# Transformer decoder layer: self-attention, cross-attention and mixture of experts

A Trainium2 kernel in raw Bass, and a series of changes to it. Each change is traced through the code, then its result is given.

The kernel runs three layer norms, rotary self-attention over 16 score units, cross-attention over 8 more, and a gated mixture of 8 routed and 2 shared experts for 1024 tokens. Each engine has its own hand-written instruction stream: PE does matmuls and transposes, ACT exponentials and copies out of PSUM, DVE statistics, softmax shifts and sums, and Pool masks, reciprocal roots and weight remainders. PSUM banks 6 and 7 are shared by 52 short-lived results listed in `MISC`: entry i uses bank 6 + i % 2, PE claims entries in list order, and `misc_full` and `misc_free` count writes and releases per bank. Rotary products go to `t12`, their sums to alternating halves of `qkr`, and `t12` later serves as `OT` for the attention output. All ordering between engines comes from explicit semaphore counts, with `wait_ge` placed before the dependent instruction.

## The inputs

The reference program's inputs, by name, type and shape:

~~~text
x: float32 [16, 64, 128]
ctx_768: float32 [16, 64, 96]
L0_attn_Wq: float32 [128, 128]
L0_attn_bq: float32 [128]
L0_attn_Wk: float32 [128, 128]
L0_attn_bk: float32 [128]
L0_attn_Wv: float32 [128, 128]
L0_attn_bv: float32 [128]
L0_attn_Wo: float32 [128, 128]
L0_attn_bo: float32 [128]
L0_xattn_Wq: float32 [128, 512]
L0_xattn_Wk: float32 [96, 512]
L0_xattn_Wv: float32 [96, 512]
L0_xattn_Wo: float32 [512, 128]
L0_xattn_bo: float32 [128]
L0_ffn_gate_w: float32 [128, 8]
L0_ffn_exp_gate: float32 [8, 128, 176]
L0_ffn_exp_up: float32 [8, 128, 176]
L0_ffn_exp_down: float32 [8, 176, 128]
L0_ffn_sh_gate: float32 [2, 128, 176]
L0_ffn_sh_up: float32 [2, 128, 176]
L0_ffn_sh_down: float32 [2, 176, 128]
~~~

## The kernel

This version passes the check below. Parts that the changes do not touch are left out, as marked.

~~~python
from contextlib import ExitStack
import numpy as np
import concourse.bass as bass
from concourse import mybir
P = 128
B, S, D = 16, 64, 128
T = B * S
NT = T // P
HALF = T // 2
TPH = NT // 2
BPH = B // 2
H1, D1 = 16, 8
G, HG = 4, 4
H2, D2 = 8, 64
HP = H2 // 2
DC = 96
E, F, NSH = 8, 176, 2
FT = (E + NSH) * F
KT = -(-FT // P)
RT = E * F // P
assert RT * P == E * F
EPS = 1e-5
SCALE1, SCALE2 = D1 ** -0.5, D2 ** -0.5
NU1, NU = 16, 24
BLK = 8
WLO = 32
ORDER = list(range(RT, KT)) + list(range(RT)) + list(range(RT)) + list(range(RT, KT))
MISC = (["ln1_0", "q_0", "k_0", "ln1_1", "q_1", "k_1", "v_0", "cv_0", "cv_1", "q_2", "k_2", "v_1",
         "q_3", "k_3", "cv_2", "cv_3", "wo_0", "ln2_0", "kx_4"]
        + [f"xq_0_{i}" for i in range(HP)] + ["kx_5", "kx_6", "wo_1", "kx_7", "ln2_1", "cv_4", "cv_5"]
        + [f"xq_1_{i}" for i in range(HP)] + ["cv_6", "xwo_0", "cv_7", "xwo_1", "xwo_2"]
        + [f"xwo_{p}" for p in range(3, 6)] + ["ln3_0", "xwo_6", "gate_0", "xwo_7"]
        + ["wt_0", "ln3_1", "gate_1", "wt_1", "y_0", "y_1"])
LN = ["ln1_0", "ln1_1", "ln2_0", "ln2_1", "ln3_0", "ln3_1"]
def decoder_layer(nc, x, ctxT, attn_w, attn_b, bias_rows, xw_q, xw_k, xw_v, xw_o, gate_w, w_gate, w_up,
                  w_down, consts, rope, selector, out):
    f32, f16, i32 = mybir.dt.float32, mybir.dt.float16, mybir.dt.int32
    ALU, ACT, AX = mybir.AluOpType, mybir.ActivationFunctionType, mybir.AxisListType
    ctx = ExitStack()
    with ctx:
        def sb(name, shape, dt=f32):
            return ctx.enter_context(nc.sbuf_tensor(name, shape, dt))
        def sem(name):
            return ctx.enter_context(nc.semaphore(name))
# ... lines 45 to 57 left out
        CH = H2 * D2
# ... lines 59 to 76 left out
        QT = 4 * S
        t12 = sb("t12", [D, 2 * HALF])
        OT = t12
# ... lines 80 to 83 left out
        VM = sb("VM", [P, 2, NT, G, 2, 32])
# ... lines 85 to 88 left out
        NE = 4
# ... lines 90 to 94 left out
        NPT = 6
        PT = sb("PT", [P, NPT, BLK * S])
# ... lines 97 to 122 left out
        bank = [ctx.enter_context(nc.psum_tensor(f"bank{i}", [P, 512], f32)) for i in range(8)]
# ... lines 124 to 144 left out
        kx_full, kx_free = sem("kx_full"), sem("kx_free")
        xn_ready = sem("xn_ready")
        var_ready = sem("var_ready")
        rstd_ready = sem("rstd_ready")
        xnT_hi = sem("xnT_hi")
        rot_ready = sem("rot_ready")
        q0_masked = sem("q0_masked")
        q_masked = sem("q_masked")
        k_masked = sem("k_masked")
        vm_ready = sem("vm_ready")
        s_full = sem("s_full")
        s_sub = sem("s_sub")
        e_ready = sem("e_ready")
# ... lines 158 to 178 left out
        stored = sem("stored")
        def misc(name):
            i = MISC.index(name)
            return i % 2, i // 2
        def misc_claim(pe, name):
            b, n = misc(name)
            if n:
                pe.wait_ge(misc_free[b], n)
            return bank[6 + b], misc_full[b]
        def misc_read(eng, name):
            b, n = misc(name)
            eng.wait_ge(misc_full[b], n + 1)
            return bank[6 + b], misc_free[b]
        def routed_before(u):
            return sum(k < RT for k in ORDER[:u])
        def rows(k):
            return min(P, FT - k * P)
        CHUNKS = []
        for src, dst in ((w_gate, wg_sb), (w_up, wu_sb)):
            CHUNKS += [(src[:, c:min(c + CH, FT)], dst, D, slice(c, min(c + CH, FT))) for c in range(0, FT, CH)]
        for k in range(0, KT - 1, CH // D):
            n = min(CH // D, KT - 1 - k)
            CHUNKS.append((w_down[k * P:(k + n) * P].rearrange("(k p) d -> p k d", p=P), wd_sb, P,
                           slice(k * D, (k + n) * D)))
        CHUNK_AT = [3, 4, 5, 6, 10, 11, 12, 13, 14, 20, 21, 22, 23]
        assert len(CHUNK_AT) == len(CHUNKS) + 1
        last = FT - (KT - 1) * P
        CHUNKS.append((w_down[(KT - 1) * P:FT], wd_sb, last, slice((KT - 1) * D, KT * D)))
        def landed(eng, c):
            eng.wait_ge(chunk_in[c % 2], 16 * (c // 2 + 1))
        block = ctx.enter_context(nc.Block())
        @block.sync
        def _(sp):
            def load(name, dst, src):
                sp.dma_start(dst, src).then_inc(ld[name], 16)
            def load_x(hf):
                sp.dma_start(x_sb[:, hf * TPH:(hf + 1) * TPH, :],
                             x[hf * HALF:(hf + 1) * HALF].rearrange("(n p) d -> p n d", p=P)).then_inc(ld[f"x{hf}"], 16)
            load_x(0)
            load("xk", xwk_sb[0:DC, :], xw_k)
# ... lines 219 to 241 left out
        def _(pool):
            def rest(dst, src, k):
                pool.wait_ge(aw_hi, k)
                nc.gpsimd.tensor_tensor(dst[1], src, dst[0], ALU.subtract).then_inc(aw_lo, 1)
            def inverse_std(k):
                pool.wait_ge(var_ready, k + 1)
                if k >= 2:
                    pool.wait_ge(xn_ready, k - 1)
                nc.gpsimd.tensor_scalar(ve[:, k % 2, :], mv[:, k % 2, :, 1], EPS, None, ALU.add).then_inc(pool_c, 1)
                pool.wait_ge(pool_c, k + 2)
                nc.gpsimd.tensor_tensor(rstd[:, k % 2, :], ve[:, k % 2, :], minus_half[:],
                                        ALU.pow).then_inc(rstd_ready, 1)
            def rotated(quad):
                for name in "qk":
                    b, n = misc(f"{name}_{quad}")
                    pool.wait_ge(misc_free[b], n + 1)
                if quad == 2:
                    pool.wait_ge(q0_masked, G)
                else:
                    pool.wait_ge(q_masked, quad - 2)
                t = t12[:, :].rearrange("p (k i t) -> p k i t", k=2, i=2)
                nc.gpsimd.tensor_tensor(qkr[:, quad % 2 * HALF:(quad % 2 + 1) * HALF].rearrange(
                    "p (k t) -> p k t", k=2), t[:, :, 0, :], t[:, :, 1, :], ALU.add).then_inc(rot_ready, 1)
            def mask_q(quad):
                pool.wait_ge(rot_ready, quad + 1)
                nc.gpsimd.tensor_tensor(qG[:, :, quad * QT:(quad + 1) * QT],
                                        qr[:, quad % 2, :].unsqueeze(1).broadcast_to([D, G, QT]),
                                        mask_g.unsqueeze(2).broadcast_to([D, G, QT]), ALU.mult).then_inc(q_masked, 1)
            def mask_k(quad):
                pool.wait_ge(rot_ready, quad + 1)
                nc.gpsimd.tensor_tensor(
                    kM[:, 4 * quad:4 * quad + 4],
                    kr[:, quad % 2, :].rearrange("p (b t) -> p b t", t=S).unsqueeze(2).broadcast_to([D, 4, HG, S]),
                    mask_h4.unsqueeze(1).unsqueeze(3).broadcast_to([D, 4, HG, S]), ALU.mult).then_inc(k_masked, 1)
            def split_chunk(c):
                _, dst, r, cols = CHUNKS[c]
                pool.wait_ge(chunk_hi, c + 1)
                nc.gpsimd.tensor_tensor(dst[0:r, 1, cols], stage[c % 2][0:r, 0:cols.stop - cols.start],
                                        dst[0:r, 0, cols], ALU.subtract).then_inc(chunk_lo, 1)
            def split_h(u):
                r = rows(ORDER[u])
                pool.wait_ge(h_hi, u + 1)
                nc.gpsimd.tensor_tensor(hs[0:r, u % 2, 1, :], hh[0:r, u % 2, :], hs[0:r, u % 2, 0, :],
                                        ALU.subtract).then_inc(h_lo, 1)
            def divide(u):
                pool.wait_ge(r_ready, u - NU1 + 1)
                v = ex[:, u % NE, :].rearrange("p (c t) -> p c t", t=S)
                nc.gpsimd.tensor_tensor(v, v, rs[:, u % NE, :].unsqueeze(2).broadcast_to([P, BLK, S]),
                                        ALU.mult).then_inc(p_ready, 1)
            def x2_bias(hf):
                b, n = misc(f"wo_{hf}")
                pool.wait_ge(misc_free[b], n + 1)
                tl = slice(hf * TPH, (hf + 1) * TPH)
                nc.gpsimd.tensor_tensor(x2b_sb[:, tl, :], x2_sb[:, tl, :],
                                        rows_sb[:, 1:2, :].broadcast_to([P, TPH, D]), ALU.add).then_inc(xb_ready, 1)
            nc.gpsimd.memset(minus_half[:], -0.5).then_inc(pool_c, 1)
            pool.wait_ge(pool_c, 1)
            inverse_std(0)
            rest([attn_w_sb[:, i].rearrange("p k d -> p (k d)") for i in range(2)], attn_raw, 1)
            inverse_std(1)
            rest([xwq_sb[:, i] for i in range(2)], xwq_raw, 2)
            nc.gpsimd.memset(VM[:], 0.0).then_inc(zeroed, 1)
            nc.gpsimd.memset(wT[:], 0.0).then_inc(zeroed, 1)
            pool.wait_ge(ld["rows"], 16)
            pool.wait_ge(xn_ready, 2)
            nc.gpsimd.tensor_tensor(xb_sb[:], x_sb[:], rows_sb[:, 0:1, :].broadcast_to([P, NT, D]),
                                    ALU.add).then_inc(xb_ready, 1)
            nc.gpsimd.memset(PTx[:], 0.0).then_inc(zeroed, 1)
            mask_q(1)
            rotated(2)
            mask_q(2)
            mask_k(2)
            for c in range(3):
                split_chunk(c)
            rotated(3)
            mask_q(3)
            mask_k(3)
            for c in range(3, 8):
                split_chunk(c)
            inverse_std(2)
            split_chunk(8)
            x2_bias(0)
            for u in range(NU1, NU):
                divide(u)
                if u == 17:
                    inverse_std(3)
                if u == 19:
                    x2_bias(1)
                if u == 23:
                    inverse_std(4)
                if 20 <= u <= 23:
                    split_chunk(u - 11)
            for u in range(2 * KT - 2):
                split_h(u)
                if u == 0:
                    inverse_std(5)
        @block.scalar
        def _(act):
            def copy_kx(i):
                hp, hf = i % HP, i // HP
                if hf == 0:
                    act.wait_ge(kx_full, i + 1)
                    ps, free = kxbank(i), kx_free
                else:
                    ps, free = misc_read(act, f"kx_{i}")
                if i == 0:
                    act.wait_ge(ld["cst"], 16)
                src = ps[:, :].rearrange("p (b t) -> p b t", t=S)
                for j in range(2):
                    ins = nc.scalar.activation(kxM[:, hp, hf * BPH:(hf + 1) * BPH, j, :], src, ACT.Copy,
                                               scale=mask_h2[:, j:j + 1])
                ins.then_inc(free, 1)
# ... lines 354 to 360 left out
            def copy_xnT(stage, hf):
                ps, _ = misc_read(act, f"ln{stage}_{hf}")
                nc.scalar.copy(xnT[:, 0, hf * HALF:(hf + 1) * HALF], ps[:, :]).then_inc(xnT_hi, 1)
            def copy_v(hf):
                if hf == 0:
                    act.wait_ge(zeroed, 1)
                ps, free = misc_read(act, f"v_{hf}")
                for b2 in range(2):
                    for h2 in range(2):
                        src = ps[b2 * S:(b2 + 1) * S, :].rearrange("p (n a h d) -> p n a h d", a=2, h=2, d=D1)[:, :, :, h2, :]
                        dst = VM[h2 * S:(h2 + 1) * S, b2, hf * TPH:(hf + 1) * TPH].rearrange(
                            "p n g a c -> p (n g) a c")
                        for a in range(2):
                            col = (2 * a + h2) * D1
                            ins = nc.scalar.copy(dst[:, :, a, col:col + D1], src[:, :, a, :])
                ins.then_inc(free, 1)
            def mask_q0():
                act.wait_ge(rot_ready, 1)
                act.wait_ge(aw_lo, 2)
                for g in range(G):
                    nc.scalar.activation(qG[:, g, 0:QT], qr[:, 0, :], ACT.Copy,
                                         scale=mask_g[:, g:g + 1]).then_inc(q0_masked, 1)
            def exponentials(u):
                act.wait_ge(s_sub, u + 1)
                if u >= NE:
                    act.wait_ge(t_full, u - NE + 1)
                nc.scalar.activation(ex[:, u % NE, :], sh[:, u % 2, :], ACT.Exp,
                                     scale=SCALE1 if u < NU1 else SCALE2).then_inc(e_ready, 1)
            def copy_t(u):
                act.wait_ge(t_full, u + 1)
                if u < NU1:
                    if u >= NPT:
                        act.wait_ge(pv_full, (u - NPT) // 4 + 1)
                    nc.scalar.copy(PT[:, u % NPT, :], tbank(u)[:, :]).then_inc(t_copied, 1)
                else:
                    if u == NU1:
                        act.wait_ge(zeroed, 3)
                    if u >= NU1 + 2:
                        act.wait_ge(pv_full, 4 + u - 2 - NU1 + 1)
                    src = tbank(u)[:, :].rearrange("p (c s) -> p c s", s=S)
                    for j in range(2):
                        r = slice(j * S, (j + 1) * S)
                        ins = nc.scalar.copy(PTx[r, u % 2, :, j, :], src[r])
                    ins.then_inc(t_copied, 1)
            def copy_cv(p):
                ps, free = misc_read(act, f"cv_{p}")
                for b2 in range(2):
                    for h2 in range(2):
                        src = ps[b2 * S:(b2 + 1) * S, :].rearrange("p (n h d) -> p n h d", h=2, d=D2)[:, :, h2, :]
                        ins = nc.scalar.copy(Vx[h2 * S:(h2 + 1) * S, 2 * p + b2, :, :], src)
                ins.then_inc(free, 1)
            def bias_ot(quad):
                act.wait_ge(pv_copied, quad + 1)
                o = OT[:, quad * QT:(quad + 1) * QT]
                nc.scalar.activation(o, o, ACT.Identity, bias=attn_b_sb[:, 4:5]).then_inc(ot_ready, 1)
            def copy_xq(hf):
                act.wait_ge(s_full, NU1 if hf else NU1 // 2)
                for hp in range(HP):
                    ps, free = misc_read(act, f"xq_{hf}_{hp}")
                    nc.scalar.copy(qx[:, hp, hf * HALF:(hf + 1) * HALF], ps[:, :]).then_inc(free, 1)
            def copy_otx(p):
                act.wait_ge(pv_full, 4 + p + 1)
                if p >= 2:
                    b, n = misc(f"xwo_{p - 2}")
                    act.wait_ge(misc_full[b], n + 1)
                nc.scalar.copy(OTx[:, p % 2, :, :].rearrange("p k s -> p (k s)"), pvb[:, :]).then_inc(pv_copied, 1)
# ... lines 427 to 443 left out
            def copy_yT(hf):
                act.wait_ge(down_done, KT * (hf + 1))
                if hf:
                    b, n = misc("y_0")
# ... lines 448 to 452 left out
            split_weights(attn_w_sb[:, 0].rearrange("p k d -> p (k d)"), attn_raw, "aw")
            copy_xnT(1, 0)
            split_weights(xwq_sb[:, 0], xwq_raw, "xq")
            copy_kx(0)
            copy_kx(1)
            copy_xnT(1, 1)
            mask_q0()
            copy_kx(2)
            for j in range(NU + 4):
                if j == 16:
                    copy_t(14)
                    copy_t(15)
                if j == 18:
                    copy_t(16)
                if j == 19:
                    copy_xnT(2, 1)
                if j < NU:
                    exponentials(j)
                if j == 17:
                    bias_ot(3)
                if j == 0:
                    copy_v(0)
                if j in (1, 2):
                    copy_cv(j - 1)
                if j in (9, 12):
                    bias_ot(j // 3 - 3)
                if j == 16:
                    bias_ot(2)
                if 2 <= j < NU + 2 and not 16 <= j <= 19:
                    copy_t(j - 2)
                if j == 3:
                    copy_kx(3)
                if j == 4:
                    copy_v(1)
                if j in (9, 12):
                    copy_cv(j // 3 - 1)
                if j == 14:
                    copy_xnT(2, 0)
                if j == 15:
                    copy_kx(4)
                    copy_xq(0)
                if j == 16:
                    copy_kx(5)
                if j == 17:
                    copy_kx(6)
                if j == 18:
                    copy_kx(7)
                if j == 19:
                    copy_t(17)
                if j == 25:
                    copy_xnT(3, 0)
                if j - 3 >= NU1 and j - 3 < NU:
                    copy_otx(j - 3 - NU1)
                if j == 19:
                    copy_cv(4)
                    copy_cv(5)
                    copy_xq(1)
                    copy_cv(6)
                if j == 20:
                    copy_cv(7)
                if j == 27:
# ... lines 514 to 529 left out
        def _(dve):
            chain = [0]
            def link(ins):
                chain[0] += 1
                ins.then_inc(dve_c, 1)
                dve.wait_ge(dve_c, chain[0])
            def statistics(k, src):
                hf = k % 2
                for n in range(TPH):
                    ins = nc.vector.bn_stats(st[:, n, :], src[:, hf * TPH + n, :])
                link(ins)
                for n in range(TPH):
                    ins = nc.vector.bn_aggr(mv[:, hf, n, :], st[:, n, :])
                ins.then_inc(var_ready, 1)
                dve.wait_ge(var_ready, k + 1)
            def normalise(k, src):
                hf = k % 2
                dve.wait_ge(rstd_ready, k + 1)
                if k >= 2:
                    b, n = misc(LN[k - 2])
                    dve.wait_ge(misc_full[b], n + 1)
                for n in range(TPH):
                    ins = nc.vector.tensor_scalar(xn_sb[:, hf, n, :], src[:, hf * TPH + n, :], mv[:, hf, n, 0:1],
                                                  rstd[:, hf, n:n + 1], ALU.subtract, ALU.mult)
                ins.then_inc(xn_ready, 1)
            def rest_xnT(k):
                tok = slice(k % 2 * HALF, (k % 2 + 1) * HALF)
                ps, free = misc_read(dve, LN[k])
                dve.wait_ge(xnT_hi, k + 1)
                nc.vector.tensor_tensor(xnT[:, 1, tok], ps[:, :], xnT[:, 0, tok], ALU.subtract).then_inc(free, 1)
            def rotate(quad):
                if quad == 0:
                    dve.wait_ge(ld["rope"], 16)
                    dve.wait_ge(ld["ab"], 16)
                if quad >= 1:
                    dve.wait_ge(rot_ready, quad)
                for k, name in enumerate("qk"):
                    ps, free = misc_read(dve, f"{name}_{quad}")
                    for i in range(2):
                        ins = nc.vector.scalar_tensor_tensor(
                            t12[:, (2 * k + i) * QT:(2 * k + i + 1) * QT].rearrange("p (b s) -> p b s", s=S),
                            ps[:, i * QT:(i + 1) * QT].rearrange("p (b s) -> p b s", s=S),
                            attn_b_sb[:, 2 * k + i:2 * k + i + 1],
                            rope_sb[:, i:i + 1, :].broadcast_to([D, 4, S]), ALU.add, ALU.mult)
                    ins.then_inc(free, 1)
                if quad >= 2:
                    return
                for name in "qk":
                    b, n = misc(f"{name}_{quad}")
                    dve.wait_ge(misc_free[b], n + 1)
                t = t12[:, :].rearrange("p (k i t) -> p k i t", k=2, i=2)
                nc.vector.tensor_tensor(qkr[:, quad % 2 * HALF:(quad % 2 + 1) * HALF].rearrange(
                    "p (k t) -> p k t", k=2), t[:, :, 0, :], t[:, :, 1, :], ALU.add).then_inc(rot_ready, 1)
                dve.wait_ge(rot_ready, quad + 1)
            def mask_k(quad):
                if quad == 0:
                    dve.wait_ge(ld["cst"], 16)
                for i in range(HG):
                    ins = nc.vector.tensor_scalar(kM[:, 4 * quad:4 * quad + 4, i, :],
                                                  kr[:, quad % 2, :].rearrange("p (b t) -> p b t", t=S),
                                                  mask_h4[:, i:i + 1], None, ALU.mult)
                ins.then_inc(k_masked, 1)
                dve.wait_ge(k_masked, quad + 1)
            def shift(u):
                dve.wait_ge(s_full, u + 1)
                v = sbank(u)[:, :].rearrange("p (c t) -> p c t", t=S)
                link(nc.vector.reduce_max(mx[:, u % 2, :], v, AX.X))
                if u >= 2:
                    dve.wait_ge(e_ready, u - 1)
                nc.vector.tensor_tensor(sh[:, u % 2, :].rearrange("p (c t) -> p c t", t=S), v,
                                        mx[:, u % 2, :].unsqueeze(2).broadcast_to([P, BLK, S]),
                                        ALU.subtract).then_inc(s_sub, 1)
            def sums(u):
                dve.wait_ge(e_ready, u + 1)
                if u >= NU1 + NE:
                    dve.wait_ge(p_ready, u - NU1 - NE + 1)
                link(nc.vector.reduce_sum(ls[:, u % NE, :], ex[:, u % NE, :].rearrange("p (c t) -> p c t", t=S), AX.X))
                nc.vector.reciprocal(rs[:, u % NE, :], ls[:, u % NE, :]).then_inc(r_ready, 1)
            def divide_ot(quad):
                dve.wait_ge(pv_full, quad + 1)
                link(nc.vector.reciprocal(rsum[:], pvb[:, QT:2 * QT]))
                if quad == 0:
                    dve.wait_ge(rot_ready, 4)
                nc.vector.tensor_tensor(OT[:, quad * QT:(quad + 1) * QT], pvb[:, 0:QT], rsum[:],
                                        ALU.mult).then_inc(pv_copied, 1)
                dve.wait_ge(pv_copied, quad + 1)
            def add_x2(hf):
# ... lines 617 to 619 left out
                nc.vector.tensor_tensor(x2_sb[:, tl, :].rearrange("p n d -> p (n d)"), ps[:, :],
                                        xb_sb[:, tl, :].rearrange("p n d -> p (n d)"), ALU.add).then_inc(free, 1)
                b, n = misc(f"wo_{hf}")
                dve.wait_ge(misc_free[b], n + 1)
            def add_x3(p):
                if p in (0, TPH):
                    dve.wait_ge(xb_ready, 2 + p // TPH)
                ps, free = misc_read(dve, f"xwo_{p}")
                nc.vector.tensor_tensor(x3_sb[:, p, :], ps[:, 0:D], x2b_sb[:, p, :], ALU.add).then_inc(free, 1)
                if p % TPH == TPH - 1:
                    b, n = misc(f"xwo_{p}")
                    dve.wait_ge(misc_free[b], n + 1)
                    b, n = misc(f"xwo_{p - 1}")
                    dve.wait_ge(misc_free[b], n + 1)
            def route_shift(hf):
                ps, free = misc_read(dve, f"gate_{hf}")
                link(nc.vector.tensor_copy(lg[:].rearrange("p n e -> p (n e)"), ps[:, 0:TPH * E]))
                nc.vector.reduce_max(lm[:], ps[:, 0:TPH * E].rearrange("p (n e) -> p n e", e=E), AX.X).then_inc(free, 1)
                b, n = misc(f"gate_{hf}")
                dve.wait_ge(misc_free[b], n + 1)
                if hf:
                    dve.wait_ge(lex_ready, hf)
                nc.vector.tensor_tensor(lsft[:], lg[:], lm[:].unsqueeze(2).broadcast_to([P, TPH, E]),
                                        ALU.subtract).then_inc(lsft_ready, 1)
            def route_compare():
                other = lg[:].unsqueeze(2).broadcast_to([P, TPH, E, E])
                own = lg[:].unsqueeze(3).broadcast_to([P, TPH, E, E])
                nc.vector.tensor_tensor(gt, other, own, ALU.is_gt)
                link(nc.vector.tensor_tensor(eq, other, own, ALU.is_equal))
            def route_rank():
                eqf = eq.rearrange("p n e f -> p n (e f)")
                link(nc.vector.tensor_tensor(eqf, eqf, tri.unsqueeze(1).broadcast_to([P, TPH, E * E]), ALU.mult))
                link(nc.vector.tensor_tensor(gt, gt, eq, ALU.add))
                link(nc.vector.reduce_sum(rank[:], gt, AX.X))
            def route_weights(hf):
# ... lines 655 to 661 left out
                nc.vector.tensor_tensor(wte[:], wk[:], wrec[:].unsqueeze(2).broadcast_to([P, TPH, E]),
                                        ALU.mult).then_inc(wte_ready, 1)
                dve.wait_ge(wte_ready, hf + 1)
            def split_wT(hf):
                if hf == 0:
                    dve.wait_ge(zeroed, 2)
                ps, free = misc_read(dve, f"wt_{hf}")
                tok = slice(hf * HALF, (hf + 1) * HALF)
                link(nc.vector.tensor_copy(wT[0:E, tok], ps[0:E, :]))
                nc.vector.tensor_tensor(wT[WLO:WLO + E, tok], ps[0:E, :], wT[0:E, tok], ALU.subtract).then_inc(free, 1)
                b, n = misc(f"wt_{hf}")
                dve.wait_ge(misc_free[b], n + 1)
            def hidden(u):
                k = ORDER[u]
                r = rows(k)
                dve.wait_ge(sg_ready, u + 1)
                dve.wait_ge(u_full, u + 1)
                if u >= 2:
                    dve.wait_ge(h_lo, u - 1)
                routed = k < RT
                dst = hu[0:r, u % 2, :] if routed else hh[0:r, u % 2, :]
                nc.vector.tensor_tensor(dst, ubank(u)[0:r, :], sg[0:r, u % 2, :], ALU.mult).then_inc(hu_ready, 1)
                dve.wait_ge(hu_ready, u + 1)
                if routed:
                    dve.wait_ge(w_full, routed_before(u) + 1)
                    nc.vector.tensor_tensor(hh[:, u % 2, :], wbank[:, :], hu[:, u % 2, :], ALU.mult).then_inc(h_ready, 1)
                else:
                    dve.sem_inc(h_ready, 1)
            def rest_h(u):
                r = rows(ORDER[u])
                dve.wait_ge(h_hi, u + 1)
                dve.wait_ge(h_lo, u)
                nc.vector.tensor_tensor(hs[0:r, u % 2, 1, :], hh[0:r, u % 2, :], hs[0:r, u % 2, 0, :],
                                        ALU.subtract).then_inc(h_lo, 1)
            def add_y(hf):
                ps, free = misc_read(dve, f"y_{hf}")
                tl = slice(hf * TPH, (hf + 1) * TPH)
                nc.vector.tensor_tensor(y_sb[:, tl, :].rearrange("p n d -> p (n d)"), ps[:, :],
                                        x3_sb[:, tl, :].rearrange("p n d -> p (n d)"), ALU.add).then_inc(y_ready, 1)
            for t in (ctxT_sb, xwk_sb, xwv_sb):
                nc.vector.memset(t[DC:P, :], 0.0).then_inc(padded, 1)
# ... lines 703 to 709 left out
            rotate(0)
            mask_k(0)
            rest_xnT(1)
            for j in range(NU + 4):
                if j < NU:
                    shift(j)
                if j == 17:
                    divide_ot(3)
                if NU1 < j < NU and j not in (18, 20):
                    sums(j - 1)
                if j == NU - 1:
                    sums(j)
                if j == 17:
                    sums(17)
                    add_x2(1)
                    statistics(3, x2_sb)
                if j == 1:
                    rotate(1)
                if j == 2:
                    mask_k(1)
                if j == 3:
                    rotate(2)
                if j == 8:
                    rotate(3)
                if j == 10:
                    dve.wait_ge(ld["gw"], 16)
                    nc.vector.tensor_copy(gate_sb[:, 0, :], gate_raw[:]).then_inc(gw_split, 1)
                    dve.wait_ge(gw_split, 1)
                    nc.vector.tensor_tensor(gate_sb[:, 1, :], gate_raw[:], gate_sb[:, 0, :],
                                            ALU.subtract).then_inc(gw_split, 1)
# ... lines 740 to 744 left out
                    add_x2(0)
                    statistics(2, x2_sb)
                if j == 15:
                    normalise(2, x2_sb)
                    rest_xnT(2)
                    divide_ot(2)
                if j == 18:
                    normalise(3, x2_sb)
                if j == 19:
                    rest_xnT(3)
                    sums(19)
                if 0 <= j - 4 - NU1 < NT:
                    add_x3(j - 4 - NU1)
                if j == 23:
                    statistics(4, x3_sb)
                if j == 24:
                    normalise(4, x3_sb)
                if j == 25:
                    rest_xnT(4)
                if j == 26:
                    route_shift(0)
                    route_compare()
                    route_rank()
                    route_weights(0)
            for u in range(2 * KT):
                hidden(u)
                if u == 0:
                    statistics(5, x3_sb)
                if u == 1:
                    split_wT(0)
                if u == 2:
                    normalise(5, x3_sb)
                if u == 4:
                    rest_xnT(5)
                if u == 6:
                    route_shift(1)
                if u == 7:
                    route_compare()
                if u == 8:
                    route_rank()
                if u == 9:
                    route_weights(1)
                if u == 11:
                    split_wT(1)
                if u == KT + 3:
                    add_y(0)
                if u == 2 * KT - 1:
                    rest_h(u - 1)
            rest_h(2 * KT - 1)
            add_y(1)
        @block.tensor
        def _(pe):
# ... lines 797 to 822 left out
            def transpose_xn(stage, hf):
                ps, full = claim(f"ln{stage}_{hf}")
                if stage == 1 and hf == 0:
                    pe.wait_ge(ld["cst"], 16)
                pe.wait_ge(xn_ready, 2 * (stage - 1) + hf + 1)
                for n in range(TPH):
                    ins = nc.tensor.transpose(ps[:, n * P:(n + 1) * P], xn_sb[:, hf, n, :], ident)
                ins.then_inc(full, 1)
            def xnT_wait(stage, hf):
                b, n = misc(f"ln{stage}_{hf}")
                pe.wait_ge(misc_free[b], n + 1)
            def queries_keys(quad):
                if quad == 0:
                    pe.wait_ge(aw_lo, 1)
                xnT_wait(1, quad // 2)
                for k, name in enumerate("qk"):
                    ps, full = claim(f"{name}_{quad}")
                    for i in range(2):
                        ins = mm3(ps[:, i * QT:(i + 1) * QT], [attn_w_sb[:, s, 2 * k + i, :] for s in range(2)],
                                  tokens(quad * QT, (quad + 1) * QT))
                    ins.then_inc(full, 1)
            def values(hf):
                xnT_wait(1, hf)
                ps, full = claim(f"v_{hf}")
                for n in range(TPH):
                    t = (hf * TPH + n) * P
                    ins = mm3(ps[:, n * P:(n + 1) * P], tokens(t, t + P), [attn_w_sb[:, s, 4, :] for s in range(2)])
                ins.then_inc(full, 1)
            def context_values(p):
                ps, full = claim(f"cv_{p}")
                if p == 0:
                    pe.wait_ge(ld["xv"], 16)
                mm(ps[:, :], ctxT_sb[:, p * P:(p + 1) * P], xwv_sb[:, :], start=True, stop=True).then_inc(full, 1)
            def scores(u):
                if u >= 3:
                    pe.wait_ge(s_sub, u - 2)
                if u < NU1:
                    quad, g = u // 4, u % 4
                    if quad == 0:
                        pe.wait_ge(q0_masked, g + 1)
                    else:
                        pe.wait_ge(q_masked, quad)
                    if g == 0:
                        pe.wait_ge(k_masked, quad + 1)
                    for pp in range(2):
                        for b2 in range(2):
                            b = 4 * quad + 2 * pp + b2
                            ins = mm(sbank(u)[b2 * S:(b2 + 1) * S, pp * HG * S:(pp + 1) * HG * S],
                                     qG[:, g, b * S:(b + 1) * S], kM[:, b].rearrange("p i t -> p (i t)"),
                                     start=True, stop=True)
                else:
                    p = u - NU1
                    if p % TPH == 0:
                        for hp in range(HP - 2, HP):
                            b, n = misc(f"xq_{p // TPH}_{hp}")
                            pe.wait_ge(misc_free[b], n + 1)
                    if p == TPH:
                        for i in (2 * HP - 2, 2 * HP - 1):
                            b, n = misc(f"kx_{i}")
                            pe.wait_ge(misc_free[b], n + 1)
                    for hp in range(HP):
                        for b2 in range(2):
                            b = 2 * p + b2
                            ins = mm(sbank(u)[b2 * S:(b2 + 1) * S, hp * P:(hp + 1) * P],
                                     qx[:, hp, b * S:(b + 1) * S], kxM[:, hp, b].rearrange("p j t -> p (j t)"),
                                     start=True, stop=True)
                ins.then_inc(s_full, 1)
            def transpose_p(u):
                if u < NU1:
                    pe.wait_ge(e_ready, u + 1)
                else:
                    pe.wait_ge(p_ready, u - NU1 + 1)
                if u < 2:
                    pe.wait_ge(kx_free, u + 1)
# ... lines 897 to 901 left out
            def attend(quad):
                pe.wait_ge(t_copied, 4 * quad + 4)
                if quad % 2 == 0:
                    b, n = misc(f"v_{quad // 2}")
                    pe.wait_ge(misc_free[b], n + 1)
                if quad == 0:
                    pe.wait_ge(kx_free, HP)
                else:
                    pe.wait_ge(pv_copied, quad)
# ... lines 911 to 932 left out
            def cross_queries(hf):
                if hf == 0:
                    pe.wait_ge(aw_lo, 2)
                xnT_wait(2, hf)
                for hp in range(HP):
                    ps, full = claim(f"xq_{hf}_{hp}")
                    mm3(ps[:, :], [xwq_sb[:, s, hp * P:(hp + 1) * P] for s in range(2)],
                        tokens(hf * HALF, (hf + 1) * HALF)).then_inc(full, 1)
            def cross_attend(p):
                u = NU1 + p
                pe.wait_ge(t_copied, u + 1)
                pe.wait_ge(pv_copied, 4 + p)
                b, n = misc(f"cv_{p}")
                pe.wait_ge(misc_free[b], n + 1)
                o = pvb[:, :].rearrange("p (j h b s) -> p j h b s", j=2, h=2, b=2)
                for j in range(2):
                    for b2 in range(2):
                        for c in range(2):
                            hp = 2 * j + c
                            ins = mm(o[c * S:(c + 1) * S, j, :, b2, :], Vx[:, 2 * p + b2, hp, :],
                                     PTx[:, u % 2, 2 * hp + b2, :, :], start=True, stop=True)
                ins.then_inc(pv_full, 1)
            def cross_project(p):
                if p == 0:
                    pe.wait_ge(ld["xo"], 16)
                ps, full = claim(f"xwo_{p}")
                pe.wait_ge(pv_copied, 4 + p + 1)
                for k in range(HP):
                    ins = mm(ps[:, 0:D], OTx[:, p % 2, k, :], xwo_sb[:, k, :], start=(k == 0), stop=(k == HP - 1))
                ins.then_inc(full, 1)
            def gate(hf):
                ps, full = claim(f"gate_{hf}")
                if hf == 0:
                    pe.wait_ge(gw_split, 2)
                xnT_wait(3, hf)
                for n in range(TPH):
                    t = (hf * TPH + n) * P
                    ins = mm3(ps[:, n * E:(n + 1) * E], tokens(t, t + P), [gate_sb[:, s, :] for s in range(2)])
                ins.then_inc(full, 1)
# ... lines 972 to 977 left out
            def expert_up(u):
# ... lines 979 to 981 left out
                if u == 0:
                    pe.wait_ge(chunk_lo, len(CHUNKS))
                    pe.wait_ge(s_sub, NU)
                    pe.wait_ge(t_copied, NU)
                if u == KT:
                    xnT_wait(3, 1)
# ... lines 988 to 993 left out
            def spread_w(u):
# ... lines 995 to 997 left out
                if routed_before(u) == hf * RT:
                    b, n = misc(f"wt_{hf}")
                    pe.wait_ge(misc_free[b], n + 1)
                    if hf == 0:
                        pe.wait_ge(ld["sel"], 16)
# ... lines 1003 to 1005 left out
            def expert_down(u):
                hf, k = u // KT, ORDER[u]
                r = rows(k)
                if u == 0:
                    pe.wait_ge(pv_copied, 4 + NT)
                if u == KT:
                    pe.wait_ge(yT_ready, 1)
                pe.wait_ge(h_lo, u + 1)
                mm3(pvb[:, :], [wd_sb[0:r, s, k * D:(k + 1) * D] for s in range(2)],
                    [hs[0:r, u % 2, s, :] for s in range(2)], start=(u % KT == 0),
                    stop=(u % KT == KT - 1)).then_inc(down_done, 1)
            def transpose_y(hf):
                ps, full = claim(f"y_{hf}")
# ... lines 1019 to 1031 left out
            scores(2)
            context_keys(3)
            values(0)
            context_values(0)
            context_values(1)
            scores(3)
            for i in range(NU):
                transpose_p(i)
                if i + 4 < NU and not 12 <= i <= 19:
                    scores(i + 4)
                if i == 0:
                    queries_keys(2)
                if i == 2:
                    values(1)
                if i in (6, 9):
                    context_values(i // 3)
                if i == 4:
                    queries_keys(3)
# ... lines 1050 to 1064 left out
                    scores(18)
                    context_keys(6)
                    project_o(1)
                    scores(19)
                    context_keys(7)
                if i == 17:
                    transpose_xn(2, 1)
                if i - 1 >= NU1:
                    cross_attend(i - 1 - NU1)
                if i == 17:
                    context_values(4)
                    context_values(5)
                    cross_queries(1)
                if i == 18:
                    context_values(6)
                    scores(20)
                    scores(21)
                if i in (18, 19):
                    scores(i + 4)
                if i - 2 >= NU1:
                    cross_project(i - 2 - NU1)
                if i == 18:
                    context_values(7)
            transpose_xn(3, 0)
            cross_attend(NT - 1)
            cross_project(NT - 2)
            gate(0)
            cross_project(NT - 1)
            for u in range(2 * KT):
                expert_up(u)
                if u == 1:
                    transpose_w(0)
# ... lines 1097 to 1130 left out
def kernel(**inputs):
# ... lines 1132 to 1156 left out
    args = [nc.dram_tensor(k, v.shape, mybir.dt.from_np(v.dtype), kind="ExternalInput").ap()
            for k, v in arrays.items()]
    out = nc.dram_tensor("out_dram", (T, D), mybir.dt.float32, kind="ExternalOutput").ap()
# ... lines 1160 to 1163 left out
~~~

## The check

Each version is built for the chip and then run in the instruction-level simulator with its race detector on. The run must end, and the outputs must be finite and agree with the reference within bounds. A version can fail by a data race (a PSUM bank conflict among them), a semaphore race, a deadlock, NaN or inf, wrong values, a read of memory that it has not written, or a refusal by the build. The simulator fills memory that was never written with NaN and refuses most reads of bytes that still belong to an earlier tile.

## Change 1, to the kernel above

This one passes the check and is taken as given; a later change starts from it.

~~~diff
--- before.py
+++ after.py
@@ -27,7 +27,7 @@
 ORDER = list(range(RT, KT)) + list(range(RT)) + list(range(RT)) + list(range(RT, KT))
 MISC = (["ln1_0", "q_0", "k_0", "ln1_1", "q_1", "k_1", "v_0", "cv_0", "cv_1", "q_2", "k_2", "v_1",
          "q_3", "k_3", "cv_2", "cv_3", "wo_0", "ln2_0", "kx_4"]
-        + [f"xq_0_{i}" for i in range(HP)] + ["kx_5", "kx_6", "wo_1", "kx_7", "ln2_1", "cv_4", "cv_5"]
+        + [f"xq_0_{i}" for i in range(HP)] + ["kx_5", "kx_6", "wo_1", "kx_7", "cv_4", "ln2_1", "cv_5"]
         + [f"xq_1_{i}" for i in range(HP)] + ["cv_6", "xwo_0", "cv_7", "xwo_1", "xwo_2"]
         + [f"xwo_{p}" for p in range(3, 6)] + ["ln3_0", "xwo_6", "gate_0", "xwo_7"]
         + ["wt_0", "ln3_1", "gate_1", "wt_1", "y_0", "y_1"])
@@ -200,7 +200,7 @@
             n = min(CH // D, KT - 1 - k)
             CHUNKS.append((w_down[k * P:(k + n) * P].rearrange("(k p) d -> p k d", p=P), wd_sb, P,
                            slice(k * D, (k + n) * D)))
-        CHUNK_AT = [3, 4, 5, 6, 10, 11, 12, 13, 14, 20, 21, 22, 23]
+        CHUNK_AT = [3, 4, 7, 8, 10, 11, 12, 13, 14, 15, 16, 20, 21]
         assert len(CHUNK_AT) == len(CHUNKS) + 1
         last = FT - (KT - 1) * P
         CHUNKS.append((w_down[(KT - 1) * P:FT], wd_sb, last, slice((KT - 1) * D, KT * D)))
@@ -251,17 +251,6 @@
                 pool.wait_ge(pool_c, k + 2)
                 nc.gpsimd.tensor_tensor(rstd[:, k % 2, :], ve[:, k % 2, :], minus_half[:],
                                         ALU.pow).then_inc(rstd_ready, 1)
-            def rotated(quad):
-                for name in "qk":
-                    b, n = misc(f"{name}_{quad}")
-                    pool.wait_ge(misc_free[b], n + 1)
-                if quad == 2:
-                    pool.wait_ge(q0_masked, G)
-                else:
-                    pool.wait_ge(q_masked, quad - 2)
-                t = t12[:, :].rearrange("p (k i t) -> p k i t", k=2, i=2)
-                nc.gpsimd.tensor_tensor(qkr[:, quad % 2 * HALF:(quad % 2 + 1) * HALF].rearrange(
-                    "p (k t) -> p k t", k=2), t[:, :, 0, :], t[:, :, 1, :], ALU.add).then_inc(rot_ready, 1)
             def mask_q(quad):
                 pool.wait_ge(rot_ready, quad + 1)
                 nc.gpsimd.tensor_tensor(qG[:, :, quad * QT:(quad + 1) * QT],
@@ -308,12 +297,10 @@
                                     ALU.add).then_inc(xb_ready, 1)
             nc.gpsimd.memset(PTx[:], 0.0).then_inc(zeroed, 1)
             mask_q(1)
-            rotated(2)
             mask_q(2)
             mask_k(2)
             for c in range(3):
                 split_chunk(c)
-            rotated(3)
             mask_q(3)
             mask_k(3)
             for c in range(3, 8):
@@ -321,6 +308,8 @@
             inverse_std(2)
             split_chunk(8)
             x2_bias(0)
+            split_chunk(9)
+            split_chunk(10)
             for u in range(NU1, NU):
                 divide(u)
                 if u == 17:
@@ -329,8 +318,8 @@
                     x2_bias(1)
                 if u == 23:
                     inverse_std(4)
-                if 20 <= u <= 23:
-                    split_chunk(u - 11)
+                if u in (20, 21):
+                    split_chunk(u - 9)
             for u in range(2 * KT - 2):
                 split_h(u)
                 if u == 0:
@@ -497,6 +486,7 @@
                     copy_kx(6)
                 if j == 18:
                     copy_kx(7)
+                    copy_cv(4)
                 if j == 19:
                     copy_t(17)
                 if j == 25:
@@ -504,7 +494,6 @@
                 if j - 3 >= NU1 and j - 3 < NU:
                     copy_otx(j - 3 - NU1)
                 if j == 19:
-                    copy_cv(4)
                     copy_cv(5)
                     copy_xq(1)
                     copy_cv(6)
@@ -572,11 +561,13 @@
                             attn_b_sb[:, 2 * k + i:2 * k + i + 1],
                             rope_sb[:, i:i + 1, :].broadcast_to([D, 4, S]), ALU.add, ALU.mult)
                     ins.then_inc(free, 1)
-                if quad >= 2:
-                    return
                 for name in "qk":
                     b, n = misc(f"{name}_{quad}")
                     dve.wait_ge(misc_free[b], n + 1)
+                if quad == 2:
+                    dve.wait_ge(q0_masked, G)
+                if quad == 3:
+                    dve.wait_ge(q_masked, 1)
                 t = t12[:, :].rearrange("p (k i t) -> p k i t", k=2, i=2)
                 nc.vector.tensor_tensor(qkr[:, quad % 2 * HALF:(quad % 2 + 1) * HALF].rearrange(
                     "p (k t) -> p k t", k=2), t[:, :, 0, :], t[:, :, 1, :], ALU.add).then_inc(rot_ready, 1)
@@ -1068,11 +1059,11 @@
                     scores(19)
                     context_keys(7)
                 if i == 17:
+                    context_values(4)
                     transpose_xn(2, 1)
                 if i - 1 >= NU1:
                     cross_attend(i - 1 - NU1)
                 if i == 17:
-                    context_values(4)
                     context_values(5)
                     cross_queries(1)
                 if i == 18:
@@ -1086,8 +1077,8 @@
                 if i == 18:
                     context_values(7)
             transpose_xn(3, 0)
+            cross_project(NT - 2)
             cross_attend(NT - 1)
-            cross_project(NT - 2)
             gate(0)
             cross_project(NT - 1)
             for u in range(2 * KT):
~~~

## Change 2, to the kernel above

~~~diff
--- before.py
+++ after.py
@@ -148,7 +148,6 @@
         rstd_ready = sem("rstd_ready")
         xnT_hi = sem("xnT_hi")
         rot_ready = sem("rot_ready")
-        q0_masked = sem("q0_masked")
         q_masked = sem("q_masked")
         k_masked = sem("k_masked")
         vm_ready = sem("vm_ready")
@@ -255,18 +254,10 @@
                 for name in "qk":
                     b, n = misc(f"{name}_{quad}")
                     pool.wait_ge(misc_free[b], n + 1)
-                if quad == 2:
-                    pool.wait_ge(q0_masked, G)
-                else:
-                    pool.wait_ge(q_masked, quad - 2)
+                pool.wait_ge(q_masked, G * (quad - 1))
                 t = t12[:, :].rearrange("p (k i t) -> p k i t", k=2, i=2)
                 nc.gpsimd.tensor_tensor(qkr[:, quad % 2 * HALF:(quad % 2 + 1) * HALF].rearrange(
                     "p (k t) -> p k t", k=2), t[:, :, 0, :], t[:, :, 1, :], ALU.add).then_inc(rot_ready, 1)
-            def mask_q(quad):
-                pool.wait_ge(rot_ready, quad + 1)
-                nc.gpsimd.tensor_tensor(qG[:, :, quad * QT:(quad + 1) * QT],
-                                        qr[:, quad % 2, :].unsqueeze(1).broadcast_to([D, G, QT]),
-                                        mask_g.unsqueeze(2).broadcast_to([D, G, QT]), ALU.mult).then_inc(q_masked, 1)
             def mask_k(quad):
                 pool.wait_ge(rot_ready, quad + 1)
                 nc.gpsimd.tensor_tensor(
@@ -307,14 +298,11 @@
             nc.gpsimd.tensor_tensor(xb_sb[:], x_sb[:], rows_sb[:, 0:1, :].broadcast_to([P, NT, D]),
                                     ALU.add).then_inc(xb_ready, 1)
             nc.gpsimd.memset(PTx[:], 0.0).then_inc(zeroed, 1)
-            mask_q(1)
             rotated(2)
-            mask_q(2)
             mask_k(2)
             for c in range(3):
                 split_chunk(c)
             rotated(3)
-            mask_q(3)
             mask_k(3)
             for c in range(3, 8):
                 split_chunk(c)
@@ -374,12 +362,13 @@
                             col = (2 * a + h2) * D1
                             ins = nc.scalar.copy(dst[:, :, a, col:col + D1], src[:, :, a, :])
                 ins.then_inc(free, 1)
-            def mask_q0():
-                act.wait_ge(rot_ready, 1)
-                act.wait_ge(aw_lo, 2)
+            def mask_q(quad):
+                act.wait_ge(rot_ready, quad + 1)
+                if quad == 0:
+                    act.wait_ge(aw_lo, 2)
                 for g in range(G):
-                    nc.scalar.activation(qG[:, g, 0:QT], qr[:, 0, :], ACT.Copy,
-                                         scale=mask_g[:, g:g + 1]).then_inc(q0_masked, 1)
+                    nc.scalar.activation(qG[:, g, quad * QT:(quad + 1) * QT], qr[:, quad % 2, :], ACT.Copy,
+                                         scale=mask_g[:, g:g + 1]).then_inc(q_masked, 1)
             def exponentials(u):
                 act.wait_ge(s_sub, u + 1)
                 if u >= NE:
@@ -456,7 +445,7 @@
             copy_kx(0)
             copy_kx(1)
             copy_xnT(1, 1)
-            mask_q0()
+            mask_q(0)
             copy_kx(2)
             for j in range(NU + 4):
                 if j == 16:
@@ -472,6 +461,7 @@
                     bias_ot(3)
                 if j == 0:
                     copy_v(0)
+                    mask_q(1)
                 if j in (1, 2):
                     copy_cv(j - 1)
                 if j in (9, 12):
@@ -480,12 +470,16 @@
                     bias_ot(2)
                 if 2 <= j < NU + 2 and not 16 <= j <= 19:
                     copy_t(j - 2)
+                if j == 4:
+                    mask_q(2)
                 if j == 3:
                     copy_kx(3)
-                if j == 4:
+                if j == 5:
                     copy_v(1)
-                if j in (9, 12):
-                    copy_cv(j // 3 - 1)
+                if j in (8, 11):
+                    copy_cv((j - 2) // 3)
+                if j == 9:
+                    mask_q(3)
                 if j == 14:
                     copy_xnT(2, 0)
                 if j == 15:
@@ -557,13 +551,15 @@
                 ps, free = misc_read(dve, LN[k])
                 dve.wait_ge(xnT_hi, k + 1)
                 nc.vector.tensor_tensor(xnT[:, 1, tok], ps[:, :], xnT[:, 0, tok], ALU.subtract).then_inc(free, 1)
-            def rotate(quad):
+            def rotate(quad, names="qk"):
                 if quad == 0:
                     dve.wait_ge(ld["rope"], 16)
                     dve.wait_ge(ld["ab"], 16)
                 if quad >= 1:
                     dve.wait_ge(rot_ready, quad)
-                for k, name in enumerate("qk"):
+                for k, name in ((0, "q"), (1, "k")):
+                    if name not in names:
+                        continue
                     ps, free = misc_read(dve, f"{name}_{quad}")
                     for i in range(2):
                         ins = nc.vector.scalar_tensor_tensor(
@@ -725,12 +721,14 @@
                     statistics(3, x2_sb)
                 if j == 1:
                     rotate(1)
+                    mask_k(1)
                 if j == 2:
-                    mask_k(1)
+                    rotate(2, "q")
                 if j == 3:
-                    rotate(2)
+                    rotate(2, "k")
                 if j == 8:
-                    rotate(3)
+                    rotate(3, "q")
+                    rotate(3, "k")
                 if j == 10:
                     dve.wait_ge(ld["gw"], 16)
                     nc.vector.tensor_copy(gate_sb[:, 0, :], gate_raw[:]).then_inc(gw_split, 1)
@@ -858,10 +856,7 @@
                     pe.wait_ge(s_sub, u - 2)
                 if u < NU1:
                     quad, g = u // 4, u % 4
-                    if quad == 0:
-                        pe.wait_ge(q0_masked, g + 1)
-                    else:
-                        pe.wait_ge(q_masked, quad)
+                    pe.wait_ge(q_masked, u + 1)
                     if g == 0:
                         pe.wait_ge(k_masked, quad + 1)
                     for pp in range(2):
@@ -1035,12 +1030,11 @@
             context_values(0)
             context_values(1)
             scores(3)
+            queries_keys(2)
             for i in range(NU):
                 transpose_p(i)
                 if i + 4 < NU and not 12 <= i <= 19:
                     scores(i + 4)
-                if i == 0:
-                    queries_keys(2)
                 if i == 2:
                     values(1)
                 if i in (6, 9):
~~~

The change moves all query masking to ACT under the single semaphore `q_masked`, splits `rotate` by name, and issues `queries_keys(2)` before the `transpose_p` loop. Two things are to be checked: whether every wait on `q_masked` covers exactly the masked heads its reader or overwriter needs, and whether `queries_keys(2)` can claim `q_2` and `k_2` without depending on `transpose_p(0)`.

`mask_q` on ACT issues four activations per quad, each adding 1 to `q_masked`, for quads 0 to 3 in turn. ACT's queue is strict FIFO, so a count of n means the first n masked groups are written. `scores(u)` reads group u = 4 * quad + g and waits for u + 1, that group's own increment. `rotated(2)` overwrites half 0 of `qkr` after 4, all reads of quad 0; `rotated(3)` overwrites half 1 after 8, all reads of quad 1. The DVE readers, `mask_k(0)` and `mask_k(1)`, wait for their own completion before DVE releases the `q` and `k` entries that `rotated` also awaits.

`q_2` is entry 9 and needs `misc_free[1]` at 4, last raised for `cv_0`; `k_2` is entry 10 and needs `misc_free[0]` at 5, last raised for `cv_1`. ACT releases these in steps 1 and 2. Until then it needs `s_sub` 3 and, for `mask_q(1)`, `rot_ready` 2 from `rotate(1)` in DVE step 1. DVE runs `shift(2)` before `rotate(2, "q")`. ACT first needs `transpose_p(0)` in `copy_t(0)`, which follows `copy_cv(1)`, so PE gets both banks first.

Verdict: it passes the check.

Result: the version passed the check.

## Change 3, on top of change 1

~~~diff
--- before.py
+++ after.py
@@ -704,8 +704,8 @@
             for j in range(NU + 4):
                 if j < NU:
                     shift(j)
-                if j == 17:
-                    divide_ot(3)
+                if 0 <= j - 5 - NU1 < NT:
+                    add_x3(j - 5 - NU1)
                 if NU1 < j < NU and j not in (18, 20):
                     sums(j - 1)
                 if j == NU - 1:
@@ -739,6 +739,8 @@
                     normalise(2, x2_sb)
                     rest_xnT(2)
                     divide_ot(2)
+                if j == 16:
+                    divide_ot(3)
                 if j == 18:
                     normalise(3, x2_sb)
                 if j == 19:
~~~

The change adds a DVE call `add_x3(j - 5 - NU1)` after `shift` in the main loop and moves `divide_ot(3)` from step 17 to step 16. Two things are to be checked: whether `attend(3)` can raise `pv_full` without any DVE work that follows `divide_ot(3)`, and whether each `xwo` entry is read and released through `misc_free` exactly once.

The printed waits of `attend(3)` are `t_copied` 16 and `pv_copied` 3. The sixteenth copy is `copy_t(15)`, issued by ACT at the top of step 16 and fed by `shift(15)` and `exponentials(15)`; the third `pv_copied` comes from `divide_ot(2)` in DVE step 15. All of this precedes `divide_ot(3)`, which no longer stands at step 17. Its move closes no circle.

The line `add_x3(j - 4 - NU1)` still stands near the end of the step. At j = 20 it runs `add_x3(0)`, which reads `xwo_0`, entry 35 in bank 7, on `misc_full[1]` 18 and raises `misc_free[1]` to 18. At j = 21, after `shift(21)`, the new line runs `add_x3(0)` again; `misc_full[1]` already holds 18, so it reads bank 7 a second time.

`xwo_1` is entry 37, bank 7, n = 18. `cross_project(1)` needs only `misc_free[1]` 18, given by the first read, and `pv_copied` 6. Its matmuls write bank 7 with nothing ordering them against the second read, which the Trainium skill's "PSUM — Partial Sum Buffer" calls a collision. The extra increment, 19, would also free bank 7 early for `xwo_3`.

Verdict: it fails with a data race.

Result: the version failed with a data race.

~~~text
PsumBankConflict: PSUM bank conflict (core 0): PE WRITE(bank7) and the earlier DVE READ(bank7) both use PSUM bank 7, partitions 0-31, and nothing orders them: the earlier instruction is DVE instruction #149 and engine PE is only synchronized with DVE instructions through #146. Two engines may not access one 2048-byte PSUM bank within the same 32-partition quadrant at the same time, reads included and whether or not their bytes overlap (here partitions 0-127 on DVE and 0-127 on PE): the bank is one single-ported RAM per partition and the hardware does not arbitrate. On trn2 the NEFF runs to completion and NRT reports TRAINIUM_NC_ERROR_TYPE_PSUM_COLLISION (NRT_EXEC_COMPLETED_WITH_ERR, code 1004), a colliding read can return corrupted data and a colliding Activation or DVE write is mostly dropped; measured for every pairing of a PE write, an Activation read or write and a DVE read or write in one block, clean across quadrants and across banks. Order the two with a semaphore wait, or put them on different banks. (neuron-cc's scheduler fences such pairs, in a pass concourse does not run; Tile serializes the accesses to each PSUM bank.)
[cut]
~~~

## Change 4, on top of change 2

~~~diff
--- before.py
+++ after.py
@@ -746,20 +746,20 @@
                     normalise(2, x2_sb)
                     rest_xnT(2)
                     divide_ot(2)
+                if j == 16:
+                    divide_ot(3)
                 if j == 18:
                     normalise(3, x2_sb)
                 if j == 19:
                     rest_xnT(3)
                     sums(19)
-                if 0 <= j - 4 - NU1 < NT:
-                    add_x3(j - 4 - NU1)
-                if j == 23:
+                if j == 24:
                     statistics(4, x3_sb)
-                if j == 24:
+                if j == 25:
                     normalise(4, x3_sb)
-                if j == 25:
+                if j == 26:
                     rest_xnT(4)
-                if j == 26:
+                if j == 27:
                     route_shift(0)
                     route_compare()
                     route_rank()
@@ -767,9 +767,10 @@
             for u in range(2 * KT):
                 hidden(u)
                 if u == 0:
-                    statistics(5, x3_sb)
+                    add_x3(NT - 1)
                 if u == 1:
                     split_wT(0)
+                    statistics(5, x3_sb)
                 if u == 2:
                     normalise(5, x3_sb)
                 if u == 4:
@@ -784,7 +785,7 @@
                     route_weights(1)
                 if u == 11:
                     split_wT(1)
-                if u == KT + 3:
+                if u == KT + 1:
                     add_y(0)
                 if u == 2 * KT - 1:
                     rest_h(u - 1)
~~~

The change adds `divide_ot(3)` at step 16, replaces the DVE main loop's `add_x3` call with `add_x3(NT - 1)` after `hidden(0)`, and shifts the later statistics, routing and `add_y(0)` steps. Two things are to be checked: whether `divide_ot(3)` raises `pv_copied` exactly once, and whether every slice of `x3_sb` is written, and its `xwo` entry released, before it is needed.

The version it starts from calls `divide_ot(3)` after `shift(17)`, under `if j == 17:`, and that line stays. The call at j = 16 writes columns 768 to 1023 of `t12` and brings `pv_copied` to 4. That lets ACT's `bias_ot(3)` rewrite the block in place and raise `ot_ready`, after which PE's `project_o(1)` reads `OT` for the `wo_1` entry.

At j = 17 DVE writes the same columns again. Its waits are `pv_full` 4, already true, and its own `dve_c` chain. None covers `bias_ot(3)` or the matmuls of `project_o(1)`; DVE takes up `wo_1` only in `add_x2(1)`, later in that step. The second write to `t12` thus races with PE's read, can drop the bias, and raises `pv_copied` to 5 one copy early.

A second fault lies in `add_x3`: only p = 7 is called, so slices 0 to 6 of `x3_sb` never get their sums. `xwo_0`, entry 35, is never released, and `cross_project(1)` waits for an eighteenth `misc_free[1]` that cannot come. PE reaches that call at i = 19, after `project_o(1)`, so the race is met first.

Verdict: it fails with a data race.

Result: the version failed with a data race.

~~~text
RaceCondition: Single-core race (core 0)
WRITE(t12) without proper synchronization with prior op READ(t12) which is PE instruction #522, but this WRITE is only synchronized with PE instructions through #510.
Prior Instruction I-2032 :  PE Matmult out=[dt.float32@bank7_set+256:[[512, 128], [1, 128]]] in=[dt.float32@wo_sb_set:[[128, 128], [1, 128]], dt.float32@t12_set+768:[[1024, 128], [1, 128]]] start_tensor_calc=True stop_tensor_calc=True tile_size=(128, 128) tile_position=(0, 0) 
Current Instruction I-992 : DVE TensorTensor wait:S[dve_c]>=26 out=[dt.float32@t12_set+768:[[1024, 128], [1, 256]]] in=[dt.float32@bank5_set:[[512, 128], [1, 256]], dt.float32@rsum_set:[[256, 128], [1, 256]]] op=AluOpType.mult  update:S[pv_copied]++1
~~~
